# A change to a kernel

A Trainium2 kernel in Tile for eight cores. Each change is traced through the code before it is run; then its result is given, and at the end why.

## The inputs

From the reference program:

~~~python
kernel_name = 'mk_pixart_resid_d2_seqx_r8_2afe81'
~~~

The reference program's inputs, by name, type and shape, before any split over the cores:

~~~text
x: bfloat16 [2, 512, 128]
ctx_1024: bfloat16 [2, 77, 128]
condB_tau: bfloat16 [2]
fside_BxS2_0: bfloat16 [2, 77]
L0_xcond_Wq: bfloat16 [128, 128]
L0_xcond_bq: bfloat16 [128]
L0_xcond_Wk: bfloat16 [128, 128]
L0_xcond_bk: bfloat16 [128]
L0_xcond_Wv: bfloat16 [128, 128]
L0_xcond_bv: bfloat16 [128]
L0_xcond_Wo: bfloat16 [128, 128]
L0_xcond_bo: bfloat16 [128]
L0_ffn_gate_W: bfloat16 [8, 128]
L0_ffn_gate_b: bfloat16 [8]
L0_ffn_wi_W: bfloat16 [512, 128]
L0_ffn_wi_b: bfloat16 [512]
L0_ffn_wo_W: bfloat16 [128, 512]
L0_ffn_wo_b: bfloat16 [128]
L0_ffn_lora_A: bfloat16 [8, 4, 128]
L0_ffn_lora_B: bfloat16 [8, 512, 4]
L1_xcond_Wq: bfloat16 [128, 128]
L1_xcond_bq: bfloat16 [128]
L1_xcond_Wk: bfloat16 [128, 128]
L1_xcond_bk: bfloat16 [128]
L1_xcond_Wv: bfloat16 [128, 128]
L1_xcond_bv: bfloat16 [128]
L1_xcond_Wo: bfloat16 [128, 128]
L1_xcond_bo: bfloat16 [128]
L1_ffn_switch_w: bfloat16 [128, 8]
L1_ffn_switch_b: bfloat16 [8]
L1_ffn_w1: bfloat16 [8, 128, 512]
L1_ffn_b1: bfloat16 [8, 512]
L1_ffn_w2: bfloat16 [8, 512, 128]
L1_ffn_b2: bfloat16 [8, 128]
~~~

## The kernel

This version passes the check below.

~~~python
from contextlib import ExitStack
import ml_dtypes
import numpy as np
import concourse.bass as bass
from concourse import mybir
BF = mybir.dt.bfloat16
F32 = mybir.dt.float32
ACT = mybir.ActivationFunctionType
ALU = mybir.AluOpType
AX = mybir.AxisListType
H, SK, D, NE, F = 16, 77, 128, 8, 512
SP_ = 80
GROUPS = [(0, 480, 0, 6), (480, 400, 6, 5), (880, 400, 11, 5)]
CHUNKS = [(0, 1, 2), (3, 4, 5), (6, 7, 8, 9)]
C = 130
def input_shard_spec():
    return {
        "x": ("core_a", ("core_b", "hbm"), None),
        "ctx_1024": ("core_a", None, None),
        "condB_tau": ("core_a",),
        "fside_BxS2_0": ("core_a", None),
    }
def _constants():
    bf = ml_dtypes.bfloat16
    p = np.arange(128)
    col = np.arange(1280)
    head, key = col // SP_, col % SP_
    oh = ((p[:, None] - 1 == head[None, :]) & (key < SK)[None, :])
    bm = np.zeros((128, 10, 128), bool)
    for j in range(10):
        row = 128 * j + p
        bm[:, j, :] = (row[:, None] // SP_ == p[None, :] // 8) & (row % SP_ < SK)[:, None]
    c = np.zeros((128, C + 257), np.float32)
    c[:, 0:128] = np.eye(128) - 1.0 / 128
    c[:, 129] = 1.0 / 128
    c[:, C:C + 128] = oh[:, 384:512]
    c[:, C + 128:C + 256] = oh[:, 768:896]
    root = np.float32(np.sqrt(128e-5))
    c[0, C + 256] = np.float32(bf(root))
    c[1, C + 256] = root - c[0, C + 256]
    return oh.astype(bf), bm.reshape(128, 1280).astype(bf), c.astype(bf)
def kernel(tc, ins, outs):
    nc = tc.nc
    with ExitStack() as es:
        cp = es.enter_context(tc.sbuf_pool(name="const", bufs=1))
        pp = es.enter_context(tc.psum_pool(name="ps", bufs=1))
        with tc.manual_schedule():
            acc = body(tc, ins, cp, pp)
        every = cp.tile([64, 8, 2, D], BF, name="every")
        dst = outs[0][:, :, :].rearrange("b s d -> (b s) d").rearrange("(r h p b) d -> h p r (b d)", r=8, h=2, b=2)
        with tc.collective(replica_groups=[list(range(8))], shared_outs=[every[:]], sems=2) as cc:
            for h in range(2):
                cc.remote_dma_broadcast_einops(every[h * 32:(h + 1) * 32], acc[h * 64:(h + 1) * 64], remote_sem=cc.sems[h],
                                               repeat="R (p b) f -> S p R b f", sizes={"b": 2})
            for h in range(2):
                cc.wait_inc(cc.sems[h], 16, acquire=[every[h * 32:(h + 1) * 32]])
        for h in range(2):
            nc.sync.dma_start(out=dst[h], in_=every[h * 32:(h + 1) * 32].rearrange("p r b d -> p r (b d)"))
def body(tc, ins, cp, pp):
    nc = tc.nc
    V, A, P, T = nc.vector, nc.scalar, nc.gpsimd, nc.tensor
    def sb(shape, dt, n):
        return cp.tile(shape, dt, name=n)
    nb = [0]
    def bank(tag):
        nb[0] += 1
        return pp.tile([128, 512], F32, name=f"{tag}_{nb[0]}", tag=tag)
    def mm(o, l, r, start, stop):
        return T.matmul(o, l, r, start=start, stop=stop, skip_group_check=True)
    def dma(e, o, i):
        e.dma_start(out=o, in_=i)
    SPQ, ACQ, PQ = nc.sync, nc.scalar, nc.gpsimd
    oh_c, bm_c, c_c = (nc.inline_tensor(a, name=f"cst{i}") for i, a in enumerate(_constants()))
    W = {k: sb([128, D], BF, "n_" + k) for k in [f"L{i}_xcond_W{c}" for i in range(2) for c in "qkvo"]}
    x_b, ctx = sb([128, D], BF, "x_b"), sb([128, D], BF, "ctx")
    hm16, hmD, ohd = sb([128, H], BF, "hm16"), sb([128, 1280], BF, "hmD"), sb([128, 1280], BF, "ohd")
    bmD, cst = sb([128, 10, D], BF, "bmD"), sb([128, C + 257], BF, "cst")
    c0b, c1b = sb([128, 1], BF, "c0b"), sb([128, 6], BF, "c1b")
    rows = sb([128, 3, D], BF, "rows")
    ga, wi, wo = sb([128, D], BF, "ga"), sb([128, 4, D], BF, "wi"), sb([128, 128, 4], BF, "wo")
    bn, bn2 = sb([128, NE, 4, 4], BF, "bn"), sb([128, 4, NE, 4], BF, "bn2")
    bT = sb([128, 128, 4], BF, "bT")
    gbB, sbB = sb([128, 8], BF, "gbB"), sb([128, 8], BF, "sbB")
    b1 = sb([128, 128, 4], BF, "b1")
    b2z = sb([128, D], BF, "b2z")
    sw = sb([128, 8], BF, "sw")
    w1 = sb([128, NE, 128, 4], BF, "w1")
    w2 = sb([128, NE, 4, D], BF, "w2")
    ident = sb([128, 128], BF, "ident")
    ones_w = sb([128, 128], BF, "ones_w")
    zt = sb([128, 8, 128], BF, "zt")
    nm = [zt[:, g, :] for g in range(3)]
    msk, lt, gal, oh1, wd = (zt[:, g, :] for g in range(3, 8))
    cen = cst[:, 0:C]
    lA = sb([33, 128], BF, "lA")
    ctxT = sb([128, 3, SP_], BF, "ctxT")
    ks = [sb([128, SP_], BF, f"ks{i}") for i in range(2)]
    ones0 = ident[:, 0:1].broadcast_to([128, 128])
    ones_d = sb([128, 128], BF, "ones_d")
    col = lambda k: ins[k][:].unsqueeze(1)
    row = lambda k: ins[k][:].unsqueeze(0)
    flat = lambda t: t.rearrange("p f c -> p (f c)")
    row3 = ohd[0:1, :].rearrange("p (h s) -> p h s", h=H)
    wz = sb([128, 128], BF, "wz")
    V.memset(wz[:], 0.0)
    V.memset(ones_w[:], 1.0)
    V.memset(ctx[64:128, :], 0.0)
    V.memset(rows[:], 0.0)
    V.memset(ohd[:], 0.0)
    V.memset(zt[:].rearrange("p a b -> p (a b)"), 0.0)
    V.memset(ctxT[:], 0.0)
    eps = sb([128, 1], F32, "eps")
    V.memset(eps[:], 1e-5)
    for i in range(2):
        V.memset(ks[i][:, SK:], 0.0)
    for g in range(3):
        V.memset(nm[g][:, 0:1], 1.0)
    V.memset(msk[:, 32:33], 1.0)
    def spread(e, h0, hn):
        o = hmD[:, h0 * SP_:(h0 + hn) * SP_].rearrange("p (h s) -> p h s", s=SP_)
        i = hm16[:, h0:h0 + hn].unsqueeze(2).broadcast_to([128, hn, SP_])
        (e.copy if e is A else e.tensor_copy)(out=o, in_=i)
    A.preload_act_table_set("natural_log_exp_and_others")
    st, mv, rstd = sb([128, 6], F32, "st"), sb([128, 2], F32, "mv"), sb([128, 1], F32, "rstd0")
    lnv = sb([128, 1], F32, "lnv0")
    P.affine_select(out=ident[:], in_=ones_w[:], pattern=[[-1, 128]], compare_op=ALU.is_equal, fill=0.0, base=0, channel_multiplier=1)
    dma(PQ, c0b[:], ins["condB_tau"][:].unsqueeze(0).broadcast_to([128, 1]))
    dma(SPQ, x_b[:], ins["x"][0])
    V.bn_stats(out=st[:], in_=x_b[:])
    V.bn_aggr(out=mv[:], in_=st[:])
    dma(PQ, row3[:, :, 0:SK], ins["fside_BxS2_0"][:, :].unsqueeze(1).broadcast_to([1, H, SK]))
    P.affine_select(out=hm16[:], in_=ones_w[:, 0:H], pattern=[[-8, H]], compare_op=ALU.is_ge, fill=0.0, base=0, channel_multiplier=1)
    P.affine_select(out=hm16[:], in_=hm16[:], pattern=[[8, H]], compare_op=ALU.is_ge, fill=0.0, base=7, channel_multiplier=-1)
    A.activation(out=lnv[:], in_=mv[:, 1:2], func=ACT.Ln, bias=eps[:], scale=1.0)
    A.activation(out=rstd[:], in_=lnv[:], func=ACT.Exp, scale=-0.5)
    spread(P, 0, 6)
    spread(P, 6, 5)
    P.memset(ga[:], 0.0)
    dma(PQ, rows[0:1, 2, :], row("L1_xcond_bk"))
    dma(PQ, c1b[:, 0:1], col("L0_xcond_bo"))
    dma(PQ, c1b[:, 1:2], col("L0_xcond_bv"))
    P.memset(lA[32:33, :], 1.0)
    P.memset(wd[0:1, :], 1.0 / D)
    P.memset(ones_d[:], 1.0 / D)
    L = lambda k: dma(SPQ, W[k][:], ins[k][:, :])
    L("L0_xcond_Wk")
    dma(SPQ, ctx[0:SK, :], ins["ctx_1024"][0])
    L("L0_xcond_Wq")
    dma(SPQ, rows[0:1, 0, :], row("L0_xcond_bk"))
    dma(SPQ, rows[0:1, 1, :], row("L0_xcond_bq"))
    dma(SPQ, ohd[1:17, :], oh_c[1:17, :])
    L("L0_xcond_Wv")
    dma(SPQ, bmD[:].rearrange("p j d -> p (j d)"), bm_c[:, :])
    dma(SPQ, cst[:], c_c[:, :])
    L("L0_xcond_Wo")
    L("L1_xcond_Wk")
    dma(SPQ, wi[:], ins["L0_ffn_wi_W"][:, :].rearrange("(p c) d -> p c d", c=4))
    dma(SPQ, ga[0:32, :], ins["L0_ffn_lora_A"][:, :, :].rearrange("e r d -> (e r) d"))
    dma(SPQ, ga[32:40, :], ins["L0_ffn_gate_W"][:, :])
    L("L1_xcond_Wq")
    dma(SPQ, c1b[:, 3:4], col("L1_xcond_bq"))
    dma(SPQ, bn[:].rearrange("p e c r -> p e (c r)"), ins["L0_ffn_lora_B"][:, :, :].rearrange("e (p c) r -> p e (c r)", c=4))
    dma(SPQ, flat(wo[:]), ins["L0_ffn_wo_W"][:, :])
    dma(SPQ, gbB[:], ins["L0_ffn_gate_b"][:].unsqueeze(0).broadcast_to([128, 8]))
    P.memset(bT[:], 0.0)
    dma(SPQ, flat(bT[32:33]), ins["L0_ffn_wi_b"][:].unsqueeze(0))
    dma(SPQ, c1b[:, 2:3], col("L0_ffn_wo_b"))
    for k in ("Wv", "Wo"):
        L("L1_xcond_" + k)
    for i, k in enumerate(("L1_xcond_bv", "L1_xcond_bo")):
        dma(SPQ, c1b[:, 4 + i:5 + i], col(k))
    dma(SPQ, sw[:], ins["L1_ffn_switch_w"][:, :])
    dma(SPQ, sbB[:], ins["L1_ffn_switch_b"][:].unsqueeze(0).broadcast_to([128, 8]))
    def warm(b, n):
        for _ in range(n):
            mm(b[:, 0:128], wz[:], wz[:], True, True)
    class Attention:
        def __init__(self, i):
            self.i = i
            self.sc = [bank(f"sc{g}") for g in range(3)]
            self.pt = sb([128, 10, 128], BF, f"pt{i}")
            self.nmT = [sb([128, 128], BF, f"nmT{i}{g}") for g in range(3)]
        def bias(self, g):
            c0, cn, _, _ = GROUPS[g]
            mm(self.sc[g][:, 0:cn], ones0, ohd[:, c0:c0 + cn], True, False)
        def score(self, g, xT, km):
            c0, cn, _, _ = GROUPS[g]
            mm(self.sc[g][:, 0:cn], xT, km[:, c0:c0 + cn], self.i == 1, True)
        def top(self, g):
            c0, cn, h0, hn = GROUPS[g]
            V.tensor_reduce(out=nm[g][:, 1 + h0:1 + h0 + hn], in_=self.sc[g][:, 0:cn].rearrange("p (h s) -> p h s", s=SP_)[:, :, 0:SK],
                            axis=AX.X, op=ALU.max, negate=True)
        def st_begin(self):
            self.sct = [bank(f"st{g}") for g in range(3)]
        def st_main(self, g, xT, km):
            for n, j in enumerate(CHUNKS[g]):
                mm(self.sct[g][:, n * 128:(n + 1) * 128], km[:, j * 128:(j + 1) * 128], xT, n == 0, False)
        def nm_T(self, g, e):
            o = bank(f"sc{g}")[:, 0:128]
            mm(o, nm[g], ident[:], True, True)
            if e is A:
                A.copy(out=self.nmT[g][:], in_=o)
            else:
                V.tensor_copy(out=self.nmT[g][:], in_=o)
        def sub(self, g):
            for n, j in enumerate(CHUNKS[g]):
                o = self.sct[g][:, n * 128:(n + 1) * 128]
                if n == 0 and g > 0:
                    mm(o, cst[:, C + (g - 1) * 128:C + g * 128], self.nmT[g - 1][:], False, False)
                mm(o, ohd[:, j * 128:(j + 1) * 128], self.nmT[g][:], False, True)
        def exp(self, g):
            ch = CHUNKS[g]
            w = len(ch) * 128
            A.activation(out=self.pt[:, ch[0]:ch[-1] + 1, :].rearrange("p j t -> p (j t)"), in_=self.sct[g][:, 0:w],
                         func=ACT.Exp, scale=float(8.0 ** -0.5))
        def sums(self, g):
            if g == 0:
                self.sm = bank("sc0")
            for j in CHUNKS[g]:
                mm(self.sm[:, 0:128], bmD[:, j, :], self.pt[:, j, :], j == 0, j == 9)
        def av(self, g):
            if g == 0:
                self.os = bank("sc2")
            for j in CHUNKS[g]:
                mm(self.os[:, 0:128], vbd[self.i][:, j, :], self.pt[:, j, :], j == 0, j == 9)
        def bias_out(self, S, ST, bo, bv):
            self.S, self.ST = S, ST
            bo, bv = bo.broadcast_to([128, 128]), bv.broadcast_to([128, 128])
            mm(S, bo, cen, False, False)
            mm(S, bv, woT[self.i][:], False, False)
            mm(ST, cen[:, 0:128], bo, False, False)
            mm(ST, woT[self.i][:, 0:128], bv, False, False)
        def finish(self):
            i = self.i
            ls, at = sb([128, 128], F32, f"ls{i}"), sb([128, 128], BF, f"at{i}")
            A.activation(out=self.sm[:, 128:256], in_=self.sm[:, 0:128], func=ACT.Ln)
            A.activation(out=ls[:], in_=self.sm[:, 128:256], func=ACT.Exp, scale=-1.0)
            V.tensor_tensor(out=at[:], in0=self.os[:, 0:128], in1=ls[:], op=ALU.mult)
            mm(self.S, at[:], woT[i][:], False, True)
            mm(self.ST, woT[i][:, 0:128], at[:], False, True)
    wkT = [sb([128, D], BF, f"wkT{i}") for i in range(2)]
    wvT = [sb([128, D], BF, f"wvT{i}") for i in range(2)]
    woT = [sb([128, C], BF, f"woT{i}") for i in range(2)]
    kbd = [sb([128, 1280], BF, f"kbd{i}") for i in range(2)]
    vun = [sb([128, 5, D], BF, f"vun{i}") for i in range(2)]
    vbd = [sb([128, 10, D], BF, f"vbd{i}") for i in range(2)]
    wqT, tau = sb([128, D], BF, "wqT"), sb([128, 1], F32, "tau")
    ctxTf = ctxT[:].rearrange("p r s -> p (r s)")
    def tr(o, src, w=128, start=True):
        mm(o[:, 0:w], src, ident[:] if w == 128 else cen, start, True)
        return o[:, 0:w]
    def key(i, b):
        mm(b[:, 0:SK], wkT[i][:], ctxTf[:, 0:SK], i == 0, False)
        mm(b[:, 0:SK], rows[:, i * 2, :], ones_w[:, 0:SK], False, True)
        V.tensor_scalar(out=ks[i][:, 0:SK], in0=b[:, 0:SK], scalar1=tau[:], scalar2=None, op0=ALU.mult)
    def key_bd(i, e, h0, hn):
        e.tensor_tensor(out=kbd[i][:, h0 * SP_:(h0 + hn) * SP_].rearrange("p (h s) -> p h s", s=SP_),
                        in0=ks[i][:].unsqueeze(1).broadcast_to([128, hn, SP_]),
                        in1=hmD[:, h0 * SP_:(h0 + hn) * SP_].rearrange("p (h s) -> p h s", s=SP_), op=ALU.mult)
    def value(i, o, j, start):
        off = (128 * j) % SP_
        mm(o, ctxTf[:, off:off + 128], wvT[i][:], start, True)
    def v_mask(i, e, j0, n):
        e.tensor_tensor(out=vbd[i][:, j0:j0 + n, :], in0=vun[i][:, j0 % 5:j0 % 5 + n, :], in1=bmD[:, j0:j0 + n, :], op=ALU.mult)
    xn0, xn0T, xT, qT = sb([128, D], BF, "xn0"), sb([128, D], BF, "xn0T"), sb([128, D], BF, "xT"), sb([128, D], BF, "qT")
    wb = bank("st2")
    warm(wb, 20)
    b_wk = tr(bank("sc0"), W["L0_xcond_Wk"][:])
    V.tensor_copy(out=wkT[0][:], in_=b_wk)
    warm(wb, 2)
    b_ctx = tr(bank("sc1"), ctx[:])
    V.tensor_scalar(out=xn0[:], in0=x_b[:], scalar1=mv[:, 0:1], scalar2=rstd[:], op0=ALU.subtract, op1=ALU.mult)
    b_xT = tr(bank("x"), x_b[:])
    V.tensor_copy(out=xT[:], in_=b_xT)
    V.tensor_copy(out=tau[:], in_=c0b[:])
    A.copy(out=ctxT[:, 0, 0:SK], in_=b_ctx[:, 0:SK])
    spread(A, 11, 5)
    warm(wb, 2)
    b_wq = tr(bank("sc2"), W["L0_xcond_Wq"][:])
    key(0, bank("st0"))
    A.copy(out=wqT[:], in_=b_wq)
    b_xn = tr(bank("st1"), xn0[:])
    A.copy(out=xn0T[:], in_=b_xn)
    A.copy(out=ctxT[:, 1:3, 0:SK], in_=b_ctx[:, 0:SK].unsqueeze(1).broadcast_to([128, 2, SK]))
    warm(wb, 2)
    key_bd(0, V, 0, 6)
    b_q = bank("s")
    mm(b_q[:, 0:128], rows[:, 1, :], ones_w[:], True, False)
    mm(b_q[:, 0:128], wqT[:], xn0T[:], False, True)
    A.copy(out=qT[:], in_=b_q[:, 0:128])
    at0 = Attention(0)
    at0.bias(0)
    key_bd(0, V, 6, 5)
    key_bd(0, V, 11, 5)
    at0.score(0, qT[:], kbd[0])
    at0.top(0)
    b_wv = tr(bank("x"), W["L0_xcond_Wv"][:])
    A.copy(out=wvT[0][:], in_=b_wv)
    at0.bias(1)
    at0.score(1, qT[:], kbd[0])
    at0.top(1)
    bv = bank("st2")
    for j in range(4):
        value(0, bv[:, j * 128:(j + 1) * 128], j, j == 0)
    value(0, b_q[:, 128:256], 4, False)
    A.copy(out=vun[0][:, 0:4, :].rearrange("p j d -> p (j d)"), in_=bv[:, 0:512])
    at0.nm_T(0, A)
    A.copy(out=vun[0][:, 4, :], in_=b_q[:, 128:256])
    at0.bias(2)
    at0.score(2, qT[:], kbd[0])
    at0.top(2)
    at0.st_begin()
    at0.st_main(0, qT[:], kbd[0])
    v_mask(0, P, 5, 3)
    v_mask(0, P, 8, 2)
    at0.st_main(1, qT[:], kbd[0])
    at0.st_main(2, qT[:], kbd[0])
    at0.nm_T(1, A)
    at0.sub(0)
    at0.exp(0)
    b_w2 = bank("x")
    b_wo = tr(b_w2[:, 0:C], W["L0_xcond_Wo"][:], C)
    b_wk1 = tr(b_w2[:, 256:384], W["L1_xcond_Wk"][:], 128, False)
    at0.nm_T(2, V)
    at0.sub(1)
    at0.exp(1)
    V.tensor_copy(out=wkT[1][:], in_=b_wk1)
    v_mask(0, V, 0, 5)
    wiT, woc = sb([128, 4, 128], BF, "wiT"), sb([128, 4, C], BF, "woc")
    wq1, wsum, wu = sb([128, D], BF, "wq1"), sb([128, 1], F32, "wsum"), sb([128, 1], F32, "wu")
    at0.sub(2)
    at0.exp(2)
    mm(b_w2[:, 464:504], ga[:, :], ident[:, 0:40], False, True)
    key(1, b_w2[:, 384:512])
    V.tensor_copy(out=woT[0][:], in_=b_wo)
    V.tensor_copy(out=gal[:, 0:40], in_=b_w2[:, 464:504])
    P.tensor_copy(out=bn2[:], in_=bn[:].rearrange("p e c r -> p c e r"))
    for h0, hn in ((0, 6), (6, 5), (11, 5)):
        key_bd(1, P, h0, hn)
    at0.sums(0)
    at0.sums(1)
    at0.av(0)
    at0.av(1)
    at0.sums(2)
    at0.av(2)
    bw = bank("sc1")
    for c in range(4):
        mm(bw[:, c * 128:(c + 1) * 128], wi[:, c, :], ident[:], c == 0, c == 3)
    S, ST = bank("s")[:, 0:C], bank("x")[:, 0:128]
    mm(S, xT[:], cen, True, False)
    mm(S[:, 128:129], ones_w[:], cst[:, C + 256:C + 257], False, False)
    mm(ST, cen[:, 0:128], xT[:], True, False)
    at0.bias_out(S, ST, c1b[:, 0:1], c1b[:, 1:2])
    V.tensor_reduce(out=wsum[:], in_=W["L1_xcond_Wq"][:], axis=AX.X, op=ALU.add)
    V.tensor_scalar(out=wu[:], in0=c1b[:, 3:4], scalar1=wsum[:], scalar2=1.0 / D, op0=ALU.subtract, op1=ALU.mult)
    V.tensor_scalar(out=wq1[:], in0=W["L1_xcond_Wq"][:], scalar1=wu[:], scalar2=None, op0=ALU.add)
    at0.finish()
    bb = bank("st0")
    for c in range(4):
        mm(bb[0:32, c * 128:(c + 1) * 128], bn2[:, c].rearrange("p e r -> p (e r)"), ident[:], c == 0, c == 3)
    b_o = [bank("st2"), bank("sc1")]
    for c in range(4):
        b_ = b_o[0] if c < 3 else b_o[1]
        mm(b_[:, (c % 3) * C:(c % 3 + 1) * C], wo[:, :, c], cen, c % 3 == 0, c >= 2)
    A.copy(out=wiT[:].rearrange("p c d -> p (c d)"), in_=bw[:])
    def stats(n):
        sq, var = sb([128, 129], F32, "sq" + n), sb([128, 1], F32, "var" + n)
        l, r = sb([128, 1], F32, "lnv" + n), sb([128, 1], F32, "rstd" + n)
        A.activation(out=sq[:], in_=S[:, 0:129], func=ACT.Square, scale=float(128.0 ** -0.5), accum_out=var[:])
        A.activation(out=l[:], in_=var[:], func=ACT.Ln)
        A.activation(out=r[:], in_=l[:], func=ACT.Exp, scale=-0.5)
        return r
    xcT1, xcb1, xnT1, diag1 = (sb([128, D], BF, n) for n in ("xcT1", "xcb1", "xnT1", "diag1"))
    g1 = sb([128, 1280], BF, "g1")
    def g1_mm(g, b):
        c0, cn, _, _ = GROUPS[g]
        mm(b[:, 0:cn], wq1[:], kbd[1][:, c0:c0 + cn], True, False)
        mm(b[:, 0:cn], wd, ohd[:, c0:c0 + cn], False, True)
    def g1_evac(g, b, e):
        c0, cn, _, _ = GROUPS[g]
        (A.copy if e is A else e.tensor_copy)(out=g1[:, c0:c0 + cn], in_=b[:, 0:cn])
    rstd1 = stats("1")
    V.tensor_copy(out=xcT1[:], in_=ST)
    V.tensor_copy(out=xcb1[:], in_=S[:, 0:128])
    bgt, blo = bank("sc0"), bank("st1")
    mm(bgt[:, 0:8], xcT1[:], gal[:, 32:40], True, True)
    mm(blo[:, 0:128], gal, xcT1[:], True, True)
    bga = bank("sc2")
    g1_mm(0, bga)
    A.copy(out=lA[0:32, :], in_=blo[0:32, 0:128])
    lg0, mx0 = sb([128, 8], F32, "lg0"), sb([128, 1], F32, "mx0")
    V.scalar_tensor_tensor(out=lg0[:], in0=bgt[:, 0:8], scalar=rstd1[:], in1=gbB[:], op0=ALU.mult, op1=ALU.add)
    V.tensor_scalar(out=diag1[:], in0=ident[:], scalar1=rstd1[:], scalar2=None, op0=ALU.mult)
    V.tensor_reduce(out=mx0[:], in_=lg0[:], axis=AX.X, op=ALU.max)
    V.tensor_scalar(out=msk[:, 0:32].rearrange("p (e r) -> p e r", r=4), in0=lg0[:].unsqueeze(2).broadcast_to([128, 8, 4]),
                    scalar1=mx0[:], scalar2=rstd1[:], op0=ALU.is_ge, op1=ALU.mult)
    b_x1 = b_o[1][:, 256:384]
    mm(b_x1, xcb1[:], diag1[:], False, True)
    A.copy(out=bT[0:32].rearrange("p f c -> p c f"), in_=bb[0:32, :].rearrange("p (c f) -> p c f", c=4))
    A.copy(out=xnT1[:], in_=b_x1)
    mm(S, c1b[:, 2:3].broadcast_to([128, 128]), cen, False, False)
    mm(ST, cen[:, 0:128], c1b[:, 2:3].broadcast_to([128, 128]), False, False)
    A.copy(out=woc[:, 0:3, :].rearrange("p c d -> p (c d)"), in_=b_o[0][:, 0:3 * C])
    A.copy(out=woc[:, 3, :], in_=b_o[1][:, 0:C])
    b_m = tr(bank("sc0"), msk)
    h0 = [bank("st1"), bank("st0")]
    hb = lambda c: h0[c // 2][:, c % 2 * 128:(c % 2 + 1) * 128]
    for c in (2, 3, 0, 1):
        mm(hb(c), wiT[:, c, :], xnT1[:], c % 2 == 0, False)
    V.tensor_tensor(out=lt[0:33, :], in0=b_m[0:33, :], in1=lA[:], op=ALU.mult)
    b_wv = tr(bank("st2"), W["L1_xcond_Wv"][:])
    V.tensor_copy(out=wvT[1][:], in_=b_wv)
    for c in (2, 3, 0, 1):
        mm(hb(c), bT[:, :, c], lt, False, c % 2 == 1)
    hT = sb([128, 4, 128], BF, "hT")
    for e, b_ in ((V, 1), (A, 0)):
        o, i_ = hT[:, 2 * b_:2 * b_ + 2, :].rearrange("p c t -> p (c t)"), h0[b_][:, 0:256]
        e.tensor_relu(out=o, in_=i_) if e is V else e.activation(out=o, in_=i_, func=ACT.Relu)
    bgb, bgc = bank("sc0"), bank("sc1")
    g1_mm(1, bgb)
    g1_evac(0, bga, V)
    g1_evac(1, bgb, V)
    for g in range(3):
        V.memset(nm[g][:, 0:1], 0.0)
    for c in (2, 3, 0, 1):
        mm(S, hT[:, c, :], woc[:, c, :], False, c == 1)
    for c in (3, 0, 1, 2):
        mm(ST, woc[:, c, 0:128], hT[:, c, :], False, c == 2)
    g1_mm(2, bgc)
    xcb2, xn2T, diag2 = sb([128, D], BF, "xcb2"), sb([128, D], BF, "xn2T"), sb([128, D], BF, "diag2")
    rstd2 = stats("2")
    V.tensor_copy(out=xcb2[:], in_=S[:, 0:128])
    V.tensor_scalar(out=diag2[:], in0=ident[:], scalar1=rstd2[:], scalar2=None, op0=ALU.mult)
    bv, bv2 = bank("st2"), bank("st1")
    for j in range(4):
        value(1, bv[:, j * 128:(j + 1) * 128], j, j == 0)
    value(1, bv2[:, 256:384], 4, True)
    b_wo = tr(bv2, W["L1_xcond_Wo"][:], C, False)
    b_x2 = bank("st0")
    mm(b_x2[:, 0:128], ones_d[:], ones_w[:], True, False)
    mm(b_x2[:, 0:128], xcb2[:], diag2[:], False, True)
    A.copy(out=xn2T[:], in_=b_x2[:, 0:128])
    g1_evac(2, bgc, V)
    A.copy(out=vun[1][:, 0:4, :].rearrange("p j d -> p (j d)"), in_=bv[:])
    A.copy(out=vun[1][:, 4, :], in_=bv2[:, 256:384])
    A.copy(out=woT[1][:], in_=b_wo)
    P.memset(b1[:], 0.0)
    P.memset(b2z[:], 0.0)
    dma(SPQ, flat(b1[0:8]), ins["L1_ffn_b1"][:, :])
    dma(SPQ, b2z[0:8, :], ins["L1_ffn_b2"][:, :])
    dma(SPQ, w1[:].rearrange("p e f c -> p e (f c)"), ins["L1_ffn_w1"][:, :, :].rearrange("e d f -> d e f"))
    dma(SPQ, w2[:].rearrange("p e c d -> p e (c d)"), ins["L1_ffn_w2"][:, :, :].rearrange("e (p c) d -> p e (c d)", c=4))
    at1 = Attention(1)
    for g in range(3):
        at1.score(g, xn2T[:], g1)
        at1.top(g)
    at1.st_begin()
    v_mask(1, P, 0, 3)
    v_mask(1, P, 3, 2)
    v_mask(1, P, 5, 2)
    at1.st_main(0, xn2T[:], g1)
    at1.st_main(2, xn2T[:], g1)
    at1.st_main(1, xn2T[:], g1)
    at1.nm_T(0, A)
    at1.nm_T(1, A)
    at1.sub(0)
    at1.exp(0)
    at1.nm_T(2, V)
    at1.sub(1)
    at1.exp(1)
    v_mask(1, V, 7, 3)
    at1.bias_out(S, ST, c1b[:, 5:6], c1b[:, 4:5])
    at1.sub(2)
    at1.exp(2)
    for g in range(3):
        at1.sums(g)
        at1.av(g)
    wb = bank("st1")
    warm(wb, 8)
    at1.finish()
    xcb3, xcT3, xnT3 = sb([128, D], BF, "xcb3"), sb([128, D], BF, "xcT3"), sb([128, D], BF, "xnT3")
    diag3 = sb([128, D], BF, "diag3")
    rstd3 = stats("3")
    A.activation(out=diag3[:], in_=ident[:], func=ACT.Copy, scale=rstd3[:])
    V.tensor_copy(out=xcT3[:], in_=ST)
    V.tensor_copy(out=xcb3[:], in_=S[:, 0:128])
    warm(wb, 5)
    bl = bank("sc1")
    mm(bl[:, 0:8], xcT3[:], sw[:], True, True)
    warm(wb, 6)
    lg, nx = sb([128, 8], F32, "lg"), sb([128, 1], F32, "nx")
    V.scalar_tensor_tensor(out=lg[:], in0=bl[:, 0:8], scalar=rstd3[:], in1=sbB[:], op0=ALU.mult, op1=ALU.add)
    V.tensor_reduce(out=nx[:], in_=lg[:], axis=AX.X, op=ALU.max, negate=True)
    b_xn = bank("st0")
    mm(b_xn[:, 0:128], xcb3[:], diag3[:], True, True)
    V.tensor_scalar(out=oh1[:, 0:8], in0=lg[:], scalar1=nx[:], scalar2=0.0, op0=ALU.add, op1=ALU.is_ge)
    pe_, ps_, pr, ohf = sb([128, 8], F32, "pe_"), sb([128, 1], F32, "ps_"), sb([128, 1], F32, "pr"), sb([128, 8], F32, "ohf")
    A.copy(out=xnT3[:], in_=b_xn[:, 0:128])
    A.activation(out=pe_[:], in_=lg[:], func=ACT.Exp, bias=nx[:], accum_out=ps_[:])
    A.preload_act_table_set("gelu_apprx_tanh_and_others")
    P.tensor_scalar(out=ohf[:], in0=lg[:], scalar1=nx[:], scalar2=0.0, op0=ALU.add, op1=ALU.is_ge)
    xm, mbu = sb([128, NE, 128], BF, "xm"), sb([128, 6, 128], BF, "mbu")
    mb = [bank("sc0"), bank("st2"), bank("sc2")]
    place = {0: (0, 0), 1: (0, 1), 2: (1, 0), 3: (1, 1), 4: (1, 2), 5: (1, 3), 6: (2, 0), 7: (2, 1)}
    for e in range(NE):
        n, k = place[e]
        mm(mb[n][:, k * 128:(k + 1) * 128], oh1[:, e:e + 1].broadcast_to([128, 128]), ident[:], k == 0, e in (1, 5, 7))
    for e, w in ((0, 1), (1, 1), (2, 2), (4, 2), (6, 2)):
        n, k = place[e]
        V.tensor_tensor(out=xm[:, e:e + w, :], in0=mb[n][:, k * 128:(k + w) * 128].rearrange("p (e t) -> p e t", e=w),
                        in1=xnT3[:].unsqueeze(1).broadcast_to([128, w, 128]), op=ALU.mult)
    b_om = tr(bank("st0"), oh1)
    omT = sb([128, 128], BF, "omT")
    A.copy(out=omT[:], in_=b_om)
    A.copy(out=mbu[:, 0:2, :].rearrange("p e t -> p (e t)"), in_=mb[1][:, 0:256])
    A.copy(out=mbu[:, 2:4, :].rearrange("p e t -> p (e t)"), in_=mb[1][:, 256:512])
    A.copy(out=mbu[:, 4:6, :].rearrange("p e t -> p (e t)"), in_=mb[2][:, 0:256])
    hh = [bank("st1"), bank("sc1")]
    h2 = sb([128, 4, 128], BF, "h2")
    hk = sb([128, 6, 4, 128], BF, "hk")
    half = lambda c: hh[c // 2][:, c % 2 * 128:(c % 2 + 1) * 128]
    def w1_mm(e, c):
        mm(half(c), w1[:, e, :, c], xm[:, e, :], e == 0 and c % 2 == 0, False)
    mean3, x3 = sb([128, 1], F32, "mean3"), sb([128, D], F32, "x3")
    V.tensor_copy(out=mean3[:], in_=S[:, 129:130])
    V.tensor_scalar(out=x3[:], in0=S[:, 0:128], scalar1=mean3[:], scalar2=None, op0=ALU.add)
    V.reciprocal(out=pr[:], in_=ps_[:])
    for e in range(4):
        for c in range(4):
            w1_mm(e, c)
    for q in range(2):
        for e in range(4, NE):
            for c in (2 * q, 2 * q + 1):
                w1_mm(e, c)
        for c in (2 * q, 2 * q + 1):
            mm(half(c), b1[:, :, c], omT[:], False, c % 2 == 1)
        A.activation(out=h2[:, 2 * q:2 * q + 2, :].rearrange("p c t -> p (c t)"), in_=hh[q][:, 0:256], func=ACT.Gelu_apprx_tanh)
        for n in (0, 2, 4):
            V.tensor_tensor(out=hk[:, n:n + 2, 2 * q:2 * q + 2, :], in0=h2[:, 2 * q:2 * q + 2, :].unsqueeze(1).broadcast_to([128, 2, 2, 128]),
                            in1=mbu[:, n:n + 2, :].unsqueeze(2).broadcast_to([128, 2, 2, 128]), op=ALU.mult)
    yA, Z = bank("sc2"), bank("sc0")
    mm(Z[:, 0:128], omT[:], b2z[:], True, False)
    tz = [sb([128, D], BF, f"tz{n}") for n in range(2)]
    def picked(es, q):
        for e in es:
            for c in (2 * q, 2 * q + 1):
                mm(Z[:, 0:128], hk[:, e, c, :], w2[:, 2 + e, c, :], False, False)
    def ys(q):
        for c in (2 * q, 2 * q + 1):
            mm(yA[:, 0:256], h2[:, c, :], w2[:, 0:2, c, :], c == 0, c == 3)
    ys(0)
    picked((0, 1, 2, 3, 4, 5), 0)
    ys(1)
    for n in range(2):
        A.activation(out=tz[n][:], in_=yA[:, n * 128:(n + 1) * 128], func=ACT.Copy, scale=ohf[:, n:n + 1])
    picked((0, 1, 2, 3, 4, 5), 1)
    for n in range(2):
        mm(Z[:, 0:128], ident[:], tz[n][:], False, n == 1)
    acc = sb([128, D], BF, "acc")
    V.scalar_tensor_tensor(out=acc[:], in0=Z[:, 0:128], scalar=pr[:], in1=x3[:], op0=ALU.mult, op1=ALU.add)
    return acc
~~~

## The check

Each version is built for the chip and then run in the instruction-level simulator with its race detector on. The run must end, and the outputs must be finite and agree with the reference within bounds. A version can fail by a data race, a semaphore race, a deadlock, NaN or inf, wrong values, a read of memory that it has not written, or a refusal by the build. The simulator fills memory that was never written with NaN and refuses most reads of bytes that still belong to an earlier tile. Tile gives a tile its slot at its first write; tiles of one tag take their slots in the order in which the code first writes them, while other ready work may be reordered; a deadlock over slots is found when the kernel is built.

## Change 1, to the kernel above

~~~diff
--- before.py
+++ after.py
@@ -11,7 +11,7 @@
 H, SK, D, NE, F = 16, 77, 128, 8, 512
 SP_ = 80
 GROUPS = [(0, 480, 0, 6), (480, 400, 6, 5), (880, 400, 11, 5)]
-CHUNKS = [(0, 1, 2), (3, 4, 5), (6, 7, 8, 9)]
+CHUNKS = [(0, 1, 2), (3, 4, 5), (6, 7), (8, 9)]
 C = 130
 def input_shard_spec():
     return {
@@ -109,6 +109,7 @@
     V.memset(ohd[:], 0.0)
     V.memset(zt[:].rearrange("p a b -> p (a b)"), 0.0)
     V.memset(ctxT[:], 0.0)
+    V.memset(ga[:], 0.0)
     eps = sb([128, 1], F32, "eps")
     V.memset(eps[:], 1e-5)
     for i in range(2):
@@ -135,7 +136,6 @@
     A.activation(out=rstd[:], in_=lnv[:], func=ACT.Exp, scale=-0.5)
     spread(P, 0, 6)
     spread(P, 6, 5)
-    P.memset(ga[:], 0.0)
     dma(PQ, rows[0:1, 2, :], row("L1_xcond_bk"))
     dma(PQ, c1b[:, 0:1], col("L0_xcond_bo"))
     dma(PQ, c1b[:, 1:2], col("L0_xcond_bv"))
@@ -192,9 +192,11 @@
                             axis=AX.X, op=ALU.max, negate=True)
         def st_begin(self):
             self.sct = [bank(f"st{g}") for g in range(3)]
-        def st_main(self, g, xT, km):
-            for n, j in enumerate(CHUNKS[g]):
-                mm(self.sct[g][:, n * 128:(n + 1) * 128], km[:, j * 128:(j + 1) * 128], xT, n == 0, False)
+        def st_main(self, k, xT, km):
+            if k == 3:
+                self.sct.append(bank("sc1"))
+            for n, j in enumerate(CHUNKS[k]):
+                mm(self.sct[k][:, n * 128:(n + 1) * 128], km[:, j * 128:(j + 1) * 128], xT, n == 0, False)
         def nm_T(self, g, e):
             o = bank(f"sc{g}")[:, 0:128]
             mm(o, nm[g], ident[:], True, True)
@@ -202,26 +204,24 @@
                 A.copy(out=self.nmT[g][:], in_=o)
             else:
                 V.tensor_copy(out=self.nmT[g][:], in_=o)
-        def sub(self, g):
-            for n, j in enumerate(CHUNKS[g]):
-                o = self.sct[g][:, n * 128:(n + 1) * 128]
-                if n == 0 and g > 0:
-                    mm(o, cst[:, C + (g - 1) * 128:C + g * 128], self.nmT[g - 1][:], False, False)
-                mm(o, ohd[:, j * 128:(j + 1) * 128], self.nmT[g][:], False, True)
-        def exp(self, g):
-            ch = CHUNKS[g]
-            w = len(ch) * 128
-            A.activation(out=self.pt[:, ch[0]:ch[-1] + 1, :].rearrange("p j t -> p (j t)"), in_=self.sct[g][:, 0:w],
+        def cross(self, k):
+            mm(self.sct[k][:, 0:128], cst[:, C + (k - 1) * 128:C + k * 128], self.nmT[k - 1][:], False, False)
+        def sub(self, k):
+            for n, j in enumerate(CHUNKS[k]):
+                mm(self.sct[k][:, n * 128:(n + 1) * 128], ohd[:, j * 128:(j + 1) * 128], self.nmT[min(k, 2)][:], False, True)
+        def exp(self, k):
+            ch = CHUNKS[k]
+            A.activation(out=self.pt[:, ch[0]:ch[-1] + 1, :].rearrange("p j t -> p (j t)"), in_=self.sct[k][:, 0:len(ch) * 128],
                          func=ACT.Exp, scale=float(8.0 ** -0.5))
-        def sums(self, g):
-            if g == 0:
+        def sums(self, k):
+            if k == 0:
                 self.sm = bank("sc0")
-            for j in CHUNKS[g]:
+            for j in CHUNKS[k]:
                 mm(self.sm[:, 0:128], bmD[:, j, :], self.pt[:, j, :], j == 0, j == 9)
-        def av(self, g):
-            if g == 0:
+        def av(self, k):
+            if k == 0:
                 self.os = bank("sc2")
-            for j in CHUNKS[g]:
+            for j in CHUNKS[k]:
                 mm(self.os[:, 0:128], vbd[self.i][:, j, :], self.pt[:, j, :], j == 0, j == 9)
         def bias_out(self, S, ST, bo, bv):
             self.S, self.ST = S, ST
@@ -305,31 +305,36 @@
     value(0, b_q[:, 128:256], 4, False)
     A.copy(out=vun[0][:, 0:4, :].rearrange("p j d -> p (j d)"), in_=bv[:, 0:512])
     at0.nm_T(0, A)
-    A.copy(out=vun[0][:, 4, :], in_=b_q[:, 128:256])
     at0.bias(2)
     at0.score(2, qT[:], kbd[0])
     at0.top(2)
     at0.st_begin()
     at0.st_main(0, qT[:], kbd[0])
+    at0.nm_T(1, A)
+    A.copy(out=vun[0][:, 4, :], in_=b_q[:, 128:256])
     v_mask(0, P, 5, 3)
     v_mask(0, P, 8, 2)
     at0.st_main(1, qT[:], kbd[0])
-    at0.st_main(2, qT[:], kbd[0])
-    at0.nm_T(1, A)
+    b_w2 = bank("x")
+    b_wk1 = tr(b_w2[:, 256:384], W["L1_xcond_Wk"][:])
+    b_wo = tr(b_w2[:, 0:C], W["L0_xcond_Wo"][:], C, False)
+    V.tensor_copy(out=wkT[1][:], in_=b_wk1)
     at0.sub(0)
     at0.exp(0)
-    b_w2 = bank("x")
-    b_wo = tr(b_w2[:, 0:C], W["L0_xcond_Wo"][:], C)
-    b_wk1 = tr(b_w2[:, 256:384], W["L1_xcond_Wk"][:], 128, False)
-    at0.nm_T(2, V)
+    at0.cross(1)
     at0.sub(1)
     at0.exp(1)
-    V.tensor_copy(out=wkT[1][:], in_=b_wk1)
+    at0.nm_T(2, V)
+    at0.st_main(2, qT[:], kbd[0])
+    at0.cross(2)
+    at0.st_main(3, qT[:], kbd[0])
     v_mask(0, V, 0, 5)
     wiT, woc = sb([128, 4, 128], BF, "wiT"), sb([128, 4, C], BF, "woc")
     wq1, wsum, wu = sb([128, D], BF, "wq1"), sb([128, 1], F32, "wsum"), sb([128, 1], F32, "wu")
     at0.sub(2)
     at0.exp(2)
+    at0.sub(3)
+    at0.exp(3)
     mm(b_w2[:, 464:504], ga[:, :], ident[:, 0:40], False, True)
     key(1, b_w2[:, 384:512])
     V.tensor_copy(out=woT[0][:], in_=b_wo)
@@ -340,9 +345,11 @@
     at0.sums(0)
     at0.sums(1)
     at0.av(0)
+    at0.sums(2)
+    at0.sums(3)
     at0.av(1)
-    at0.sums(2)
     at0.av(2)
+    at0.av(3)
     bw = bank("sc1")
     for c in range(4):
         mm(bw[:, c * 128:(c + 1) * 128], wi[:, c, :], ident[:], c == 0, c == 3)
@@ -351,17 +358,18 @@
     mm(S[:, 128:129], ones_w[:], cst[:, C + 256:C + 257], False, False)
     mm(ST, cen[:, 0:128], xT[:], True, False)
     at0.bias_out(S, ST, c1b[:, 0:1], c1b[:, 1:2])
+    b_o = [bank("st2")]
+    for c in range(3):
+        mm(b_o[0][:, c * C:(c + 1) * C], wo[:, :, c], cen, c == 0, c == 2)
     V.tensor_reduce(out=wsum[:], in_=W["L1_xcond_Wq"][:], axis=AX.X, op=ALU.add)
     V.tensor_scalar(out=wu[:], in0=c1b[:, 3:4], scalar1=wsum[:], scalar2=1.0 / D, op0=ALU.subtract, op1=ALU.mult)
     V.tensor_scalar(out=wq1[:], in0=W["L1_xcond_Wq"][:], scalar1=wu[:], scalar2=None, op0=ALU.add)
     at0.finish()
+    b_o.append(bank("sc1"))
     bb = bank("st0")
     for c in range(4):
         mm(bb[0:32, c * 128:(c + 1) * 128], bn2[:, c].rearrange("p e r -> p (e r)"), ident[:], c == 0, c == 3)
-    b_o = [bank("st2"), bank("sc1")]
-    for c in range(4):
-        b_ = b_o[0] if c < 3 else b_o[1]
-        mm(b_[:, (c % 3) * C:(c % 3 + 1) * C], wo[:, :, c], cen, c % 3 == 0, c >= 2)
+    mm(b_o[1][:, 0:C], wo[:, :, 3], cen, True, True)
     A.copy(out=wiT[:].rearrange("p c d -> p (c d)"), in_=bw[:])
     def stats(n):
         sq, var = sb([128, 129], F32, "sq" + n), sb([128, 1], F32, "var" + n)
@@ -460,23 +468,33 @@
     v_mask(1, P, 5, 2)
     at1.st_main(0, xn2T[:], g1)
     at1.st_main(2, xn2T[:], g1)
+    at1.nm_T(0, A)
     at1.st_main(1, xn2T[:], g1)
-    at1.nm_T(0, A)
     at1.nm_T(1, A)
     at1.sub(0)
     at1.exp(0)
+    at1.cross(1)
     at1.nm_T(2, V)
     at1.sub(1)
     at1.exp(1)
     v_mask(1, V, 7, 3)
-    at1.bias_out(S, ST, c1b[:, 5:6], c1b[:, 4:5])
+    at1.st_main(3, xn2T[:], g1)
+    at1.cross(2)
     at1.sub(2)
     at1.exp(2)
-    for g in range(3):
-        at1.sums(g)
-        at1.av(g)
+    at1.sub(3)
+    at1.exp(3)
+    at1.sums(0)
+    at1.sums(1)
+    at1.av(0)
+    at1.sums(2)
+    at1.sums(3)
+    at1.av(1)
+    at1.av(2)
+    at1.av(3)
+    at1.bias_out(S, ST, c1b[:, 5:6], c1b[:, 4:5])
     wb = bank("st1")
-    warm(wb, 8)
+    warm(wb, 4)
     at1.finish()
     xcb3, xcT3, xnT3 = sb([128, D], BF, "xcb3"), sb([128, D], BF, "xcT3"), sb([128, D], BF, "xnT3")
     diag3 = sb([128, D], BF, "diag3")
@@ -536,7 +554,7 @@
             mm(half(c), b1[:, :, c], omT[:], False, c % 2 == 1)
         A.activation(out=h2[:, 2 * q:2 * q + 2, :].rearrange("p c t -> p (c t)"), in_=hh[q][:, 0:256], func=ACT.Gelu_apprx_tanh)
         for n in (0, 2, 4):
-            V.tensor_tensor(out=hk[:, n:n + 2, 2 * q:2 * q + 2, :], in0=h2[:, 2 * q:2 * q + 2, :].unsqueeze(1).broadcast_to([128, 2, 2, 128]),
+            (P if (n, q) == (4, 0) else V).tensor_tensor(out=hk[:, n:n + 2, 2 * q:2 * q + 2, :], in0=h2[:, 2 * q:2 * q + 2, :].unsqueeze(1).broadcast_to([128, 2, 2, 128]),
                             in1=mbu[:, n:n + 2, :].unsqueeze(2).broadcast_to([128, 2, 2, 128]), op=ALU.mult)
     yA, Z = bank("sc2"), bank("sc0")
     mm(Z[:, 0:128], omT[:], b2z[:], True, False)
@@ -549,13 +567,19 @@
         for c in (2 * q, 2 * q + 1):
             mm(yA[:, 0:256], h2[:, c, :], w2[:, 0:2, c, :], c == 0, c == 3)
     ys(0)
-    picked((0, 1, 2, 3, 4, 5), 0)
+    picked((0, 1), 0)
     ys(1)
     for n in range(2):
         A.activation(out=tz[n][:], in_=yA[:, n * 128:(n + 1) * 128], func=ACT.Copy, scale=ohf[:, n:n + 1])
-    picked((0, 1, 2, 3, 4, 5), 1)
+    picked((2, 3), 0)
+    picked((4, 5), 0)
+    picked((0, 1), 1)
+    picked((2, 3), 1)
     for n in range(2):
-        mm(Z[:, 0:128], ident[:], tz[n][:], False, n == 1)
+        mm(Z[:, 0:128], ident[:], tz[n][:], False, False)
+    for e in (4, 5):
+        for c in (2, 3):
+            mm(Z[:, 0:128], hk[:, e, c, :], w2[:, 2 + e, c, :], False, (e, c) == (5, 3))
     acc = sb([128, D], BF, "acc")
     V.scalar_tensor_tensor(out=acc[:], in0=Z[:, 0:128], scalar=pr[:], in1=x3[:], op0=ALU.mult, op1=ALU.add)
     return acc
~~~

### Trace

1. Hunks in order.
   - `CHUNKS` becomes four groups, with `(6, 7)` and `(8, 9)`.
   - The memset of `ga` moves from Pool to Vector, earlier.
   - `st_main` takes a fourth tile from tag `sc1` at k == 3.
   - `sub` splits into `cross` and `sub`; `exp`, `sums` and `av` are indexed by k.
   - Layer 0 is reordered: `nm_T(1)` and `b_w2` (tag `x`) move earlier, `st_main(2)` later, and the `start` flags of `b_wk1` and `b_wo` swap.
   - `sums`/`av` are interleaved; three `wo` products go before `finish`.
   - Layer 1 is reordered, `bias_out` moves later, and `warm(wb, 8)` becomes 4.
   - One `hk` product goes to Pool.
   - The order of the `picked` sums changes.

2. Do the chunks still carry the right maxima? Columns are head*80+key. Chunks 0-2 are columns 0-383, heads 0-4, all in group 0, so `nmT[0]` serves. Chunk 3 is 384-511, heads 4-6: `cross(1)` adds heads 4, 5 from `cst[:, C:C+128]` = `oh[:, 384:512]` with `nmT[0]`, and `sub(1)` adds head 6 from `nmT[1]`. Chunks 4, 5 are heads 6-9. Chunk 6 is 768-895, heads 9-11: `cross(2)` uses `oh[:, 768:896]` with `nmT[1]`, and `sub(2)` uses `nmT[2]`. Chunk 7 is 896-1023, heads 11 and 12. Chunks 8, 9 are heads 12-15, and `min(3, 2)` picks `nmT[2]`. Row 0 of `oh` is zero, so `cross` does not add the bias row a second time. The masks match the old ones.

3. The fourth tile: does `self.sct[3]` exist, and is its accumulation clean? `st_begin` makes three entries; the append makes index 3 before the loop reads it. In `st_main(3)`, n = 0 writes 0:128 with start, which clears the written bits of the bank, and n = 1 writes 128:256 without start onto clear bits, so it overwrites. The Trainium skill's page on PSUM states this bank-wide clear. `sub(3)` then adds over the same columns, and `exp(3)` reads 0:256 into `pt[:, 8:10, :]`. All read columns are written.

4. Slots of `sc1` in layer 0, from the scores to `b_o[1]`: `sc[1]` of scores, the `nm_T(1)` tile, `sct[3]`, `bw`, `b_o[1]`. `nm_T(1)` needs the score tile free, and its last reader is `top(1)` on Vector, issued earlier. `sct[3]` needs the Scalar copy to `nmT[1]`, issued earlier. `bw` needs `exp(3)`, earlier in the code and fed by Tensor work that precedes `bw`. `b_o[1]` needs `A.copy(out=wiT...)`, which the code places after the matmul. Could that cycle? The Scalar queue before that copy holds `finish`'s two activations, which need only `sums`, and the copy itself reads `bw`; none needs `b_o[1]`. No cycle.

5. Other slots in layer 0. `b_w2` takes `x` after `b_wv`, whose reader is the earlier copy to `wvT[0]`. `sct[2]` takes `st2` after `bv`, read by the earlier `vun` copy. `b_o[0]` takes `st2` after `exp(2)`. `sm` takes `sc0` after the `nm_T(0)` copy, and `os` takes `sc2` after Vector's `nm_T(2)` copy. `bb` takes `st0` after `exp(0)`. `ST` takes `x` after the three Vector readers of `b_w2`, all earlier. Each wait points backwards.

6. Flags in `b_w2`: `tr(b_w2[:, 256:384], ...)` now starts, clearing the bank. `b_wo` at 0:130 has start False on clear bits, and 464:504 likewise. `key(1, b_w2[:, 384:512])` writes 384:461 with `i == 0` False, then adds the bias row. No later start hits this tile, so no region is lost and no old sum is added. Vector's read of `b_wk1` shares the bank with Tensor writes before and after; Tile orders accesses to a bank by two engines.

7. Is `b_wk1` read under its name first? It is assigned before `V.tensor_copy(out=wkT[1][:], in_=b_wk1)`; `key(1)` comes later. The load of `L1_xcond_Wk` is in the same earlier DMA list.

8. Moved readers: `v_mask(0, P, 8, 2)` reads `vun[0][:, 3:5]`. The copy of slot 4 is now after `nm_T(1, A)` but still before the mask. `ga` is memset on Vector, then the two `ga` DMAs write rows 0:32 and 32:40 later in the code, so the loads overwrite zeros, not the reverse.

9. The in-order queues around `nm_T(1)`: Tensor runs `score(2)`, `st_main(0)`, then `nm_T(1)`, which needs `top(1)`. Vector reaches `top(1)` after `score(1)`. Scalar's copy sits before the `vun` slot 4 copy, whose matmul precedes it. Nothing earlier on Vector or Scalar needs something later on Tensor.

10. `sums` and `av` use separate banks, `sc0` and `sc2`. The start is at j = 0 and the stop at j = 9; order 0, 1, then 2, 3 keeps each j once. In layer 0 `vbd` 0-4 come from Vector and 5-9 from Pool, before `av`.

11. The `wo` products: c = 0, 1, 2 fill 0:390 of `b_o[0]` with one start. c = 3 starts `b_o[1]`, and `b_x1` later writes 256:384 with start False on clear bits. `finish` writes `S` and `ST` in other banks, so the earlier start cannot disturb them.

12. Layer 1: after the scores, first writes are `st0`, `st2`, `sc0` (`nm_T(0)`), `st1`, `sc1` (`nm_T(1)`), then `sc2` and `sct[3]` in `sc1`. `nm_T(1)` is copied by Scalar before `st_main(3)` takes that slot. `cross(1)` follows `st_main(1)` and the `nmT[0]` copy; `cross(2)` follows `st_main(2)` and the `nmT[1]` copy. `bias_out` still precedes `finish`, so `self.S` is set. `bl` takes `sc1` after `exp(3)`, and `wb` takes `st1` after `exp(1)`. Fewer warm matmuls touch no result.

13. The Pool product for (4, 0): inputs `h2` and `mbu[:, 4:6]`, output `hk[:, 4:6, 0:2]`, all SBUF bf16. Pool may not touch PSUM, and none is here. Pool already runs such a `tensor_tensor` with a broadcast input in `key_bd`; the three free dimensions are the ones Vector used. Its output is disjoint from Vector's, and Tile orders the `picked((4, 5), 0)` read.

14. Terms of `Z`: q = 0 pairs (0,1), (2,3), (4,5); q = 1 pairs (0,1), (2,3); two `tz`; then e = 4, 5 with c = 2, 3. That is 24 products plus two, each once, with the single start on `b2z`. `yA` is in `sc2`, so its start leaves `Z` alone.

15. No fault was met. The riskiest new access is the fourth score tile in `sc1`, between `nm_T(1)` and `bw`; it is closed by the Scalar copy to `nmT[1]` standing before `at0.st_main(3, ...)` and by `exp(3)` standing before `bw`. The forecast is a pass, with some doubt left for the builder's treatment of the reordered slots.

Verdict before the run: it passes the check (chance of passing: 90 in 100).

### Result

The version passed the check.

## Why change 1 passed

A near version read memory that it had not written, or went out of bounds:

~~~text
concourse.bass_interp.WorkerFailure: Worker process crashed during simulation: 1 (exit code 1), 2 (exit code 1), 3 (exit code 1), 4 (exit code 1), 5 (exit code 1), 6 (exit code 1), 7 (exit code 1), 8 (exit code 1)
Worker 1 raised RuntimeError: Attempt to read data for sbuf tensor vun0_217 (id: 59) accessed memory that's partially uninitialized
(The other workers' errors are in this exception's `raised`, and on stderr.)
~~~

From that version to this one:

~~~diff
--- before.py
+++ after.py
@@ -312,7 +312,7 @@
     at0.st_main(0, qT[:], kbd[0])
     at0.nm_T(1, A)
+    A.copy(out=vun[0][:, 4, :], in_=b_q[:, 128:256])
     v_mask(0, P, 5, 3)
     v_mask(0, P, 8, 2)
-    A.copy(out=vun[0][:, 4, :], in_=b_q[:, 128:256])
     at0.st_main(1, qT[:], kbd[0])
     b_w2 = bank("x")
~~~

The riskiest place is the moved evacuation of the fifth value block. The mask `v_mask(0, P, 5, 3)` covers j0 % 5 = 0, so it reads `vun[0][:, 0:3, :]`; `v_mask(0, P, 8, 2)` starts at 8 % 5 = 3 and reads `vun[0][:, 3:5, :]`, which includes slot 4. Slot 4 has a single writer in layer 0, `A.copy(out=vun[0][:, 4, :], in_=b_q[:, 128:256])`. The change pushes that copy past `at0.nm_T(1, A)` but keeps it in front of both masks.

Tile takes dependencies from the order in which the code traces accesses: a read traced after the write waits for it, while a read traced first has no writer to wait for. That rule comes from the language's dependency tracking.

The near version differs only by putting the copy after the two masks. Its message, a read of `vun0_217` that is "partially uninitialized", fits: slots 0 to 3 had been written by `A.copy(out=vun[0][:, 0:4, :]...)`, slot 4 had not. The message names the tensor but not the reader; by the code it is `v_mask(0, P, 8, 2)`, the only read of slot 4 that the near version places in front of the copy.

On a chip. No chip run of this version is shown, and a pass in the simulator leaves that open.

The trace in hindsight. Step 8 decided it: it named the reader of `vun[0][:, 3:5]`, its moved writer, and their order. Step 15 ranked the fourth score tile in `sc1` as riskiest; the run of the near version shows that the `vun` slot 4 copy was the edge that gave way, though step 8 had closed it.

Step 5 is false in "the three Vector readers of `b_w2`": there are four, the copies to `wkT[1]`, `woT[0]` and `gal` and the `tensor_scalar` in `key(1, ...)`. All four stand before `ST`, so its conclusion holds. Step 14 is right in its count, "That is 24 products plus two". The printed calls give 12 products for q = 0 and 8 for q = 1, then 4 from e = 4, 5 with c = 2, 3: 24, plus two `tz`, plus the `b2z` start, so 27 matmuls in `Z`. Its claim that each product occurs once holds too.

The pass settles the doubt in step 15 about the slots: the build found no deadlock.

To carry over. When an evacuation copy into one slice of a tile is moved, work out which slots each later reader's index expression covers (here `j0 % 5`) and check that the copy is still written in the code before the first reader of its slice.
